# A change to a kernel

A Trainium2 kernel in raw Bass. Each change is traced through the code before it is run; then its result is given, and at the end why.

## The inputs

From the reference program:

~~~python
kernel_name = 'mk_adaln_attn_ffn_d4_seqx_r8_3d57d4'
~~~

The reference program's inputs, by name, type and shape:

~~~text
x: float32 [8, 256, 128]
cond_1024: float32 [8, 128]
fside_Bx1x1024x16_0: float32 [8, 1, 128, 16]
L0_cond_W1: float32 [128, 128]
L0_cond_b1: float32 [128]
L0_cond_W2: float32 [128, 128]
L0_cond_b2: float32 [128]
L0_attn_Wq: float32 [128, 128]
L0_attn_Wk: float32 [128, 32]
L0_attn_Wv: float32 [128, 32]
L0_attn_Wo: float32 [128, 128]
L0_cond2_Wx: float32 [128, 512]
L0_cond2_Wh: float32 [128, 512]
L0_cond2_b: float32 [512]
L0_ffn_weight: float32 [128, 128]
L0_ffn_bias: float32 [128]
L1_attn_w_qkv: float32 [128, 384]
L1_attn_w_proj: float32 [128, 128]
L1_cond2_router_w: float32 [8, 128]
L1_cond2_router_t_w: float32 [8, 128]
L1_cond2_router_bias: float32 [8]
L1_cond2_sw1: float32 [256, 128]
L1_cond2_sw3: float32 [256, 128]
L1_cond2_sw2: float32 [128, 256]
L1_cond2_rw1: float32 [8, 64, 128]
L1_cond2_rw2: float32 [8, 128, 64]
L1_ffn_Wg: float32 [128, 8]
L1_ffn_W1: float32 [8, 128, 256]
L1_ffn_b1: float32 [8, 256]
L1_ffn_W2: float32 [8, 256, 128]
L1_ffn_b2: float32 [8, 128]
L2_cond_Wx: float32 [128, 512]
L2_cond_Wh: float32 [128, 512]
L2_cond_b: float32 [512]
L2_attn_W_in: float32 [128, 128]
L2_attn_W_k: float32 [256, 128]
L2_attn_W_v: float32 [256, 128]
L2_attn_W_q: float32 [256, 128]
L2_attn_W_beta: float32 [256, 128]
L2_attn_b_beta: float32 [8, 32]
L2_attn_W_out: float32 [128, 256]
L2_cond2_Wx: float32 [128, 128]
L2_cond2_Wh: float32 [128, 128]
L2_cond2_b: float32 [128]
L2_ffn_w_gate: float32 [512, 128]
L2_ffn_w_up: float32 [512, 128]
L2_ffn_w_down: float32 [128, 512]
L3_cond_W: float32 [128, 128]
L3_cond_fc_bias: float32 [128]
L3_attn_Wq: float32 [128, 128]
L3_attn_Wk: float32 [128, 128]
L3_attn_Wv: float32 [128, 128]
L3_attn_Wg: float32 [128, 128]
L3_cond2_Wx: float32 [128, 512]
L3_cond2_Wh: float32 [128, 512]
L3_cond2_b: float32 [512]
L3_ffn_router_w: float32 [8, 128]
L3_ffn_gate_w: float32 [8, 128, 256]
L3_ffn_gate_b: float32 [8, 256]
L3_ffn_up_w: float32 [8, 128, 256]
L3_ffn_up_b: float32 [8, 256]
L3_ffn_down_w: float32 [8, 256, 128]
L3_ffn_down_b: float32 [8, 128]
~~~

## The kernel

This version passes the check below. Parts that the changes do not touch are left out, as marked.

~~~python
from contextlib import ExitStack
import numpy as np
import concourse.bass as bass
from concourse import mybir
F32 = mybir.dt.float32
I32 = mybir.dt.int32
BF16 = mybir.dt.bfloat16
ALU = mybir.AluOpType
ACT = mybir.ActivationFunctionType
AX_X = mybir.AxisListType.X
RMAX = bass.bass_isa.ReduceOp.max
RADD = bass.bass_isa.ReduceOp.add
B, T, D = 8, 256, 128
TOK = B * T
P = 128
CHUNK = 512
NCHUNK = TOK // CHUNK
def high(ap):
    dims = "abcd"[:ap.ndim - 1]
    return ap.bitcast(BF16).rearrange(f"{' '.join(dims)} (n two) -> {' '.join(dims)} two n", two=2)[
        tuple(slice(None) for _ in dims) + (1,)]
STAGE_SEMAPHORES = []
class Memory:
    def __init__(self, nc, stack, tag):
        self.nc, self.stack, self.tag = nc, stack, tag
    def sb(self, name, shape, dt=F32):
        return self.stack.enter_context(self.nc.sbuf_tensor(f"{self.tag}_{name}", shape, dt))
    def ps(self, name, shape, dt=F32):
        return self.stack.enter_context(self.nc.psum_tensor(f"{self.tag}_{name}", shape, dt))
    def sem(self, name):
        sem = self.nc.alloc_semaphore(f"{self.tag}_{name}")
        if self.tag != "main":
            STAGE_SEMAPHORES.append(sem)
        return sem
# ... lines 35 to 37 left out
        def _(pool):
            nc.clear_and_free_semaphores(list(STAGE_SEMAPHORES))
            STAGE_SEMAPHORES.clear()
STEPS_IN_BODY = 4
def lstm_stage(nc, tag, src, dst, wx, wh, bias, h0, ident):
    with ExitStack() as stack:
        mem = Memory(nc, stack, tag)
        xw = mem.sb("xw", [P, T * 4 * B])
        gates = mem.sb("gates", [P, 4 * B])
        both = mem.sb("both", [P, 2 * B])
        half_bias = mem.sb("half_bias", [P, 4])
        w_scaled = mem.sb("w_scaled", [P, 4 * P])
        h_ring = mem.sb("h_ring", [P, STEPS_IN_BODY, B])
        h_rest, h_low = mem.sb("h_rest", [P, B]), mem.sb("h_low", [P, B], BF16)
        w_part = [mem.sb(f"w_part{n}", [P, 4 * P], BF16) for n in range(3)]
        w_rest = mem.sb("w_rest", [P, 4 * P])
        pre = mem.ps("pre", [P, 4, CHUNK])
        acc = mem.ps("acc", [P, 2, CHUNK])
        acc_o = mem.ps("acc_o", [P, 2, CHUNK])
        out_gate = mem.sb("out_gate", [P, B])
        o_psum = mem.sem("o_psum")
        cand_cell, state, tanh_c = gates[:, 2 * B:4 * B], gates[:, 3 * B:4 * B], pre[:, 3, 0:B]
        xw_psum, xw_act, xw_dve = mem.sem("xw_psum"), mem.sem("xw_act"), mem.sem("xw_dve")
        w_split = mem.sem("w_split")
        gates_psum, gates_ready = mem.sem("gates_psum"), mem.sem("gates_ready")
        mul_ready, cell_ready, tanh_ready = mem.sem("mul_ready"), mem.sem("cell_ready"), mem.sem("tanh_ready")
        h_ready, rest_ready, low_ready = mem.sem("h_ready"), mem.sem("rest_ready"), mem.sem("low_ready")
        table_ready, h_saved, bias_ready = mem.sem("table_ready"), mem.sem("h_saved"), mem.sem("bias_ready")
        FIRST, LAST = (0, 1, 3), (2,)
# ... lines 67 to 69 left out
        U = STEPS_IN_BODY
# ... lines 71 to 133 left out
                def split(u, s):
                    h = h_ring[:, u, :]
                    dve.wait_ge(h_ready, s)
                    nc.vector.tensor_tensor(h_rest[:, :], h, high(h), ALU.subtract).then_inc(rest_ready, 1)
                    dve.wait_ge(rest_ready, s)
                    nc.vector.tensor_tensor(h_low[:, :], h_rest[:, :], high(h_rest[:, :]), ALU.subtract).then_inc(low_ready, 1)
# ... lines 140 to 188 left out
SLOTS = 2 * TC
KN_EPS = 1e-6
BH = B // 2
# ... lines 192 to 196 left out
def recurrent_stages(nc, tag, x, y, wx, wh, bias, w_in, w_tok, w_q, beta_bias, w_out, sel_v, mask_r, mask_k, mask_q, mask_l, gate_sel,
                     r_wx, r_wh, r_bias, h0, ident, ident_bf):
    with ExitStack() as stack:
        mem = Memory(nc, stack, tag)
        cand_cell, tanh_c = mem.sb("cand_cell", [P, 2 * B]), mem.sb("tanh_c", [P, B])
        h_ring = mem.sb("h_ring", [P, SLOTS, B])
        h_rest, h_mid, h_low = mem.sb("h_rest", [P, B]), mem.sb("h_mid", [P, B], BF16), mem.sb("h_low", [P, B], BF16)
        w_part = [mem.sb(f"w_part{n}", [P, 4 * P], BF16) for n in range(3)]
        w_rest = mem.sb("w_rest", [P, 4 * P])
# ... lines 206 to 211 left out
        ssq, norm, inv = mem.sb("ssq", [P, HEADS2]), mem.sb("norm", [P, HEADS2]), mem.sb("inv", [P, HEADS2])
# ... lines 213 to 221 left out
        state, beta_s, pre = (mem.sb(n, [P, 4 * P]) for n in ("state", "beta_s", "pre"))
# ... lines 223 to 230 left out
        y_b, x_b = y.rearrange("p (b t) -> p b t", t=T), x.rearrange("p (b t) -> p b t", t=T)
# ... lines 232 to 254 left out
        def steps(wave, lo=0, hi=TC):
            return slice(wave * TC + lo, wave * TC + hi)
        BODIES = NTC + 4
        LSTM_PIECES = {0: (0,), 3: (1,), 4: (2,), 5: (3,)}, {1: (0, 1), 2: (2,), 4: (3,)}
# ... lines 259 to 609 left out
                nc.gpsimd.tensor_copy(w_part[0][:, :], wh).then_inc(s["w_split"], 1)
                pool.wait_ge(s["w_split"], 1)
                nc.gpsimd.tensor_tensor(w_rest[:, :], wh, w_part[0][:, :], ALU.subtract).then_inc(s["w_split"], 1)
                pool.wait_ge(s["w_split"], 2)
                nc.gpsimd.tensor_copy(w_part[1][:, :], w_rest[:, :]).then_inc(s["w_split"], 1)
                pool.wait_ge(s["w_split"], 3)
                nc.gpsimd.tensor_tensor(w_part[2][:, :], w_rest[:, :], w_part[1][:, :], ALU.subtract).then_inc(s["w_split"], 1)
# ... lines 617 to 647 left out
                    nc.vector.tensor_tensor(h_rest[:, :], h, high(h), ALU.subtract).then_inc(s["rest_ready"], 1)
                    dve.wait_ge(s["rest_ready"], n + 2)
                    nc.vector.tensor_tensor(h_low[:, :], h_rest[:, :], high(h_rest[:, :]), ALU.subtract).then_inc(s["low_ready"], 1)
# ... lines 651 to 662 left out
                    nc.vector.tensor_tensor(h_low[:, :], rest, h_mid[:, :], ALU.subtract).then_inc(s["low_ready"], 1)
# ... lines 664 to 735 left out
                nc.vector.tensor_copy(h_ring[:, SLOTS - 1, :], h0).then_inc(s["h_ready"], 1)
# ... lines 737 to 867 left out
NHEAD, HD = 16, 8
QUAD = 32
NQUAD = 4
RUNS = NHEAD // NQUAD
HALF = T // 2
SPAN = HALF + T
# ... lines 874 to 876 left out
    scale = float(HD) ** -0.5
# ... lines 878 to 880 left out
        mem = Memory(nc, stack, tag)
# ... lines 882 to 891 left out
        prob = mem.sb("prob", [P, 2, NQUAD, SPAN])
# ... lines 893 to 941 left out
                    nc.tensor.matmul(m_ps[:, 0:T], wo, heads_t[:, :], start=True, stop=True).then_inc(s["out_psum"], 1)
# ... lines 943 to 1144 left out
                    nc.vector.tensor_tensor(x[:, here(n)], m_ps[:, 0:T], x[:, here(n)], ALU.add).then_inc(s["x_added"], 1)
# ... lines 1146 to 1177 left out
        mem = Memory(nc, stack, tag)
        ps = mem.ps("ps", [P, 2, B])
        z, sig, h, gate = (mem.sb(n, [P, B]) for n in ("z", "sig", "h", "gate"))
        z_psum, sig_ready, z_ready, h_ready = (mem.sem(n) for n in ("z_psum", "sig_ready", "z_ready", "h_ready"))
        gate_psum, gate_ready, factor_ready, done = (mem.sem(n) for n in ("gate_psum", "gate_ready", "factor_ready", "done"))
        with nc.Block() as block:
            @block.tensor
            def _(pe):
                nc.tensor.matmul(ps[:, 0, :], w1, cond, start=True, stop=True).then_inc(z_psum, 1)
                pe.wait_ge(h_ready, 1)
                nc.tensor.matmul(ps[:, 1, :], w2, h[:, :], start=True, stop=True).then_inc(gate_psum, 1)
            @block.scalar
            def _(act):
                act.wait_ge(z_psum, 1)
                nc.scalar.activation(sig[:, :], ps[:, 0, :], ACT.Sigmoid, bias=b1).then_inc(sig_ready, 1)
                act.wait_ge(gate_psum, 1)
                nc.scalar.activation(gate[:, :], ps[:, 1, :], ACT.Sigmoid, bias=b2).then_inc(gate_ready, 1)
            @block.vector
            def _(dve):
                dve.wait_ge(sig_ready, 1)
                nc.vector.tensor_scalar(z[:, :], ps[:, 0, :], b1, None, ALU.add).then_inc(z_ready, 1)
                dve.wait_ge(z_ready, 1)
                nc.vector.tensor_tensor(h[:, :], z[:, :], sig[:, :], ALU.mult).then_inc(h_ready, 1)
                dve.wait_ge(gate_ready, 1)
                nc.vector.tensor_scalar(sig[:, :], gate[:, :], 1.0, None, ALU.add).then_inc(factor_ready, 1)
                dve.wait_ge(factor_ready, 1)
                nc.vector.tensor_tensor(dst.rearrange("p (b t) -> p b t", t=T), x.rearrange("p (b t) -> p b t", t=T),
                                        sig[:, :].unsqueeze(2).broadcast_to([P, B, T]), ALU.mult).then_inc(done, 1)
# ... lines 1206 to 1208 left out
    both = np.stack([cols, np.concatenate([cols[..., half:], cols[..., :half]], -1)], 1)
# ... lines 1210 to 1224 left out
NEXP = 8
TILES = CHUNK // P
FAR = 3.0e38
MAGIC = 1.5 * 2.0 ** 23
def over_experts(ap):
    return ap.unsqueeze(2).broadcast_to([P, TILES, NEXP])
def over_tiles(ap):
    return ap.unsqueeze(1).broadcast_to([P, TILES, NEXP])
def top2(nc, dve, score, rank, buf, one, picked, chain, at):
    best, buf2 = one
# ... lines 1235 to 1245 left out
        last = nc.vector.tensor_tensor(hit, buf, over_experts(best), ALU.is_equal)
# ... lines 1247 to 1257 left out
def expert_stage(nc, tag, src, x, router, w_gate, b_gate, w_up, b_up, w_down, b_down, rank, ident):
    glu = w_up is not None
    with ExitStack() as stack:
        mem = Memory(nc, stack, tag)
        y = mem.sb("y", [P, CHUNK])
        small = {n: mem.sb(n, [P, TILES, NEXP]) for n in ("prob", "buf", "buf2", "picked", "share", "score")}
        best, norm = mem.sb("best", [P, TILES]), mem.sb("norm", [P, TILES])
        prob, buf, buf2, picked, share, score = (small[n][:, :, :] for n in small)
        share_t = mem.sb("share_t", [NEXP, CHUNK])
        sig, part = mem.sb("sig", [P, 2, CHUNK]), mem.sb("part", [P, 2, CHUNK])
        hidden = mem.sb("hidden", [P, 2, 2, CHUNK])
        acc = mem.sb("acc", [P, TILES, P])
        h_ps = mem.ps("h_ps", [P, 4, CHUNK])
        out_ps = mem.ps("out_ps", [P, 2, TILES, P])
        log_ps, turn_ps = mem.ps("log_ps", [P, CHUNK]), mem.ps("turn_ps", [P, CHUNK])
        logits = log_ps[:, 0:TILES * NEXP].rearrange("p (a e) -> p a e", e=NEXP)
# ... lines 1274 to 1278 left out
        with nc.Block() as block:
            @block.gpsimd
            def _(pool):
                pool.sem_inc(s["log_psum"], 1)
                with pool.Fori(0, NCHUNK) as c:
                    pool.wait_ge(s["log_psum"], c + 1)
                    nc.gpsimd.tensor_copy(y[:, :], src[:, bass.ds(c * CHUNK, CHUNK)]).then_inc(s["y_ready"], 1)
            @block.tensor
            def _(pe):
                def first_layer(c, e):
                    here = src[:, bass.ds(c * CHUNK, CHUNK)]
                    for n in range(2):
                        unit = 2 * NEXP * c + 2 * e + n
# ... lines 1292 to 1302 left out
                def second_layer(c, e):
                    pe.wait_ge(s["h_ready"], 2 * NEXP * c + 2 * e + (4 if glu else 2))
                    if e >= 2:
                        pe.wait_ge(s["acc_ready"], TILES * (NEXP * c + e - 1))
                    for a in range(TILES):
                        for n in range(2):
                            last = nc.tensor.matmul(out_ps[:, e % 2, a, :], hidden[:, e % 2, n, a * P:(a + 1) * P],
                                                    w_down[:, e, n, :], start=(n == 0), stop=(n == 1))
                    last.then_inc(s["out_psum"], 1)
# ... lines 1312 to 1340 left out
            def _(act):
                with act.Fori(0, NCHUNK) as c:
                    act.wait_ge(s["exp_in"], c + 1)
                    nc.scalar.activation(prob, score, ACT.Exp).then_inc(s["exp_ready"], 1)
                    for e in range(NEXP):
                        for n in range(2):
                            unit = 2 * NEXP * c + 2 * e + n
                            act.wait_ge(s["h_psum"], unit + 1)
                            if glu:
                                nc.scalar.activation(sig[:, n, :], h_ps[:, 2 * n, :], ACT.Sigmoid,
                                                     bias=b_gate[:, e, n:n + 1]).then_inc(s["sig_ready"], 1)
                            else:
                                if e >= 2:
                                    act.wait_ge(s["out_psum"], NEXP * c + e - 1)
                                nc.scalar.activation(hidden[:, e % 2, n, :], h_ps[:, 2 * (e % 2) + n, :], ACT.Relu,
                                                     bias=b_gate[:, e, n:n + 1]).then_inc(s["h_ready"], 1)
            @block.vector
            def _(dve):
                dve.sem_inc(s["x_added"], 1)
                if glu:
                    dve.sem_inc(s["h_ready"], 2)
                chain = s["chain"]
                def route(c):
# ... lines 1364 to 1367 left out
                    nc.vector.tensor_tensor(score, logits, over_experts(best[:, :]), ALU.subtract).then_inc(s["exp_in"], 1)
# ... lines 1369 to 1380 left out
                    if glu:
                        nc.vector.tensor_tensor(buf, prob, picked, ALU.mult).then_inc(chain, 1)
                        dve.wait_ge(chain, at + 1)
                        nc.vector.tensor_reduce(norm[:, :], buf, AX_X, ALU.add).then_inc(chain, 1)
                        dve.wait_ge(chain, at + 2)
                        nc.vector.tensor_scalar(norm[:, :], norm[:, :], 1e-9, None, ALU.add).then_inc(chain, 1)
                        dve.wait_ge(chain, at + 3)
                        nc.vector.reciprocal(best[:, :], norm[:, :]).then_inc(chain, 1)
                        dve.wait_ge(chain, at + 4)
                        nc.vector.tensor_tensor(share, buf, over_experts(best[:, :]), ALU.mult).then_inc(s["share_ready"], 1)
                        nc.vector.sem_inc(chain, 1)
                    else:
                        nc.vector.tensor_tensor(share, prob, picked, ALU.mult).then_inc(s["share_ready"], 1)
                        nc.vector.sem_inc(chain, 1)
                def turned_shares(c):
                    dve.wait_ge(s["share_psum"], c + 1)
                    nc.vector.tensor_copy(share_t[:, :], turn_ps[0:NEXP, :]).then_inc(s["share_t_ready"], 1)
                def output_biases(c):
                    dve.wait_ge(s["bias_psum"], c + 1)
                    nc.vector.tensor_copy(acc[:, :, :].rearrange("p a d -> p (a d)"), log_ps[:, :]).then_inc(s["bias_ready"], 1)
                def hidden_layer(c, e):
                    for n in range(2):
                        unit = 2 * NEXP * c + 2 * e + n
                        dve.wait_ge(s["sig_ready"], unit + 1)
                        nc.vector.scalar_tensor_tensor(part[:, n, :], h_ps[:, 2 * n, :], b_gate[:, e, n:n + 1],
                                                       sig[:, n, :], ALU.add, ALU.mult).then_inc(s["part_ready"], 1)
                        dve.wait_ge(s["part_ready"], unit + 1)
                        if e >= 2:
                            dve.wait_ge(s["out_psum"], NEXP * c + e - 1)
                        nc.vector.scalar_tensor_tensor(hidden[:, e % 2, n, :], h_ps[:, 2 * n + 1, :],
                                                       b_up[:, e, n:n + 1], part[:, n, :], ALU.add,
                                                       ALU.mult).then_inc(s["h_ready"], 1)
                def add_expert(c, e):
                    dve.wait_ge(s["out_psum"], NEXP * c + e + 1)
                    if e == 0:
                        dve.wait_ge(s["bias_ready"], c + 1)
                    else:
                        dve.wait_ge(s["acc_ready"], TILES * (NEXP * c + e))
                    for a in range(TILES):
                        nc.vector.scalar_tensor_tensor(acc[:, a, :], out_ps[:, e % 2, a, :], share[:, a, e:e + 1],
                                                       acc[:, a, :], ALU.mult, ALU.add).then_inc(s["acc_ready"], 1)
                with dve.Fori(0, NCHUNK) as c:
                    route(c)
                    if glu:
                        hidden_layer(c, 0)
                    turned_shares(c)
                    if glu:
                        hidden_layer(c, 1)
                    output_biases(c)
                    for e in range(NEXP):
                        if glu and 1 <= e < NEXP - 1:
                            hidden_layer(c, e + 1)
                        add_expert(c, e)
# ... lines 1434 to 1439 stand in the diff
        cond_w = mem.sb("cond_w", [P, B, NEXP])
        t_bias = mem.sb("t_bias", [P, B, NEXP])
        y = mem.sb("y", [P, CHUNK])
        small = {n: mem.sb(n, [P, TILES, NEXP]) for n in ("prob", "buf", "buf2", "picked", "share", "score")}
        prob, buf, buf2, picked, share, score = (small[n][:, :, :] for n in small)
        best, norm, have, even = (mem.sb(n, [P, TILES]) for n in ("best", "norm", "have", "even"))
        sig, part = mem.sb("sig", [P, 2, CHUNK]), mem.sb("part", [P, 2, CHUNK])
        shared = mem.sb("shared", [P, 2, CHUNK])
        routed = mem.sb("routed", [P, NEXP // 2, CHUNK])
        acc = mem.sb("acc", [P, TILES, P])
        h_ps = mem.ps("h_ps", [P, 4, CHUNK])
        out_ps = mem.ps("out_ps", [P, 2, TILES, P])
        log_ps, turn_ps = mem.ps("log_ps", [P, CHUNK]), mem.ps("turn_ps", [P, CHUNK])
        logits = log_ps[:, 0:TILES * NEXP].rearrange("p (a e) -> p a e", e=NEXP)
        names = ("cond_w_ready", "t_psum", "t_bias_ready", "y_ready", "log_psum", "chain", "score_in", "prob_ready",
                 "s_psum", "sig_ready", "part_ready", "shared_ready", "r_psum", "routed_ready", "out_psum", "acc_ready",
                 "turn_psum", "dst_ready")
        s = {n: mem.sem(n) for n in names}
        ROUTE = TOP2_OPS + 9
        with nc.Block() as block:
            @block.gpsimd
            def _(pool):
                pool.sem_inc(s["log_psum"], 1)
                with pool.Fori(0, NCHUNK) as c:
                    pool.wait_ge(s["log_psum"], c + 1)
                    nc.gpsimd.tensor_copy(y[:, :], src[:, bass.ds(c * CHUNK, CHUNK)]).then_inc(s["y_ready"], 1)
            @block.tensor
            def _(pe):
# ... lines 1468 to 1470 left out
                with pe.Fori(0, NCHUNK) as c:
                    here = src[:, bass.ds(c * CHUNK, CHUNK)]
# ... lines 1473 to 1475 left out
                    last.then_inc(s["log_psum"], 1)
# ... lines 1477 to 1488 left out
                    last.then_inc(s["out_psum"], 1)
# ... lines 1490 to 1504 left out
            def _(act):
                with act.Fori(0, NCHUNK) as c:
# ... lines 1507 to 1515 left out
                    nc.scalar.activation(dst[:, bass.ds(c * CHUNK, CHUNK)], turn_ps[:, :], ACT.Identity,
                                         scale=1.0 / 3.0).then_inc(s["dst_ready"], 1)
            @block.vector
            def _(dve):
# ... lines 1520 to 1527 left out
                def route(c):
# ... lines 1529 to 1568 left out
                    nc.vector.tensor_copy(acc[:, :, :], out_ps[:, 0, :, :]).then_inc(s["acc_ready"], TILES)
# ... lines 1570 to 1578 left out
        mem = Memory(nc, stack, tag)
# ... lines 1580 to 1587 left out
        ps = mem.ps("ps", [P, NCHUNK, CHUNK])
        sizes_ready, all_ready, chain = mem.sem("sizes_ready"), mem.sem("all_ready"), mem.sem("chain")
# ... lines 1590 to 1592 left out
            def _(pool):
                pool.wait_ge(sizes_ready, 2)
                nc.gpsimd.partition_all_reduce(most_all[:, :], most[:, :], P, RMAX).then_inc(all_ready, 1)
                nc.gpsimd.partition_all_reduce(size_all[:, :], size[:, :], P, RADD).then_inc(all_ready, 1)
# ... lines 1597 to 1626 left out
            def _(pe):
                pe.wait_ge(chain, 10)
                for c in range(NCHUNK):
                    nc.tensor.matmul(ps[:, c, :], wq[:, :], xq[:, c * CHUNK:(c + 1) * CHUNK],
                                     start=True, stop=True).then_inc(out_psum, 1)
# ... lines 1632 to 1868 left out
            def _(act):
                nc.scalar.activation(size[:, :, :], xb, ACT.Abs).then_inc(size_ready, 1)
                act.wait_ge(p_ready, 1)
                nc.scalar.activation(p[:, :, :], p[:, :, :], ACT.Exp, scale=2.0).then_inc(exp_ready, 1)
# ... lines 1873 to 1920 left out
            def _(pe):
                with pe.Fori(0, B // 2) as i:
                    for u in range(2):
                        b = i * 2 + u
                        here = x[:, bass.ds(b * T, T)]
                        pe.wait_ge(z_ready, b + 1)
                        nc.tensor.matmul(z_ps[:, u, 0:T], v_all, here, start=True, stop=True).then_inc(z_psum, 1)
                        pe.wait_ge(dst_ready, b + 1)
                        nc.tensor.matmul(y_ps[:, u, 0:T], w, here, start=True, stop=False)
                        pe.wait_ge(z_ready, b + 3)
                        nc.tensor.matmul(y_ps[:, u, 0:T], u_all, z[:, u, :], start=False, stop=True).then_inc(y_psum, 1)
            @block.vector
            def _(dve):
                nc.vector.tensor_scalar(bias[:, :], cond, fc_bias, None, ALU.add).then_inc(bias_ready, 1)
                dve.sem_inc(z_ready, 2)
                dve.sem_inc(y_psum, 2)
                with dve.Fori(0, B // 2) as i:
                    for u in range(2):
                        b = i * 2 + u
                        dve.wait_ge(z_psum, b + 1)
                        dve.wait_ge(y_psum, b + 1)
                        nc.vector.tensor_scalar(z[:, u, :], z_ps[:, u, 0:T], pick[:, bass.ds(b, 1)], None,
                                                ALU.mult).then_inc(z_ready, 1)
            @block.scalar
            def _(act):
                act.sem_inc(dst_ready, 2)
                act.wait_ge(bias_ready, 1)
                with act.Fori(0, B // 2) as i:
                    for u in range(2):
                        b = i * 2 + u
                        act.wait_ge(y_psum, b + 3)
                        nc.scalar.activation(dst[:, bass.ds(b * T, T)], y_ps[:, u, 0:T], ACT.Gelu,
                                             bias=bias[:, bass.ds(b, 1)]).then_inc(dst_ready, 1)
# ... lines 1954 to 2235 left out
def packs(i):
# ... lines 2237 to 2242 left out
    base = {
# ... lines 2244 to 2248 left out
        "rank": np.tile(np.arange(NEXP, 0, -1, dtype=np.float32), (P, 1)),
# ... lines 2250 to 2278 left out
    l3 = {
# ... lines 2280 to 2292 left out
def packed(pack):
    total = sum(int(np.prod(a.shape[1:])) for a in pack.values())
    whole = np.zeros((P, total), np.float32)
# ... lines 2296 to 2302 left out
def views(buffer, places):
    letters = "abc"
    out = {}
    for name, (at, shape) in places.items():
        part = buffer[0:shape[0], at:at + int(np.prod(shape[1:]))]
        if len(shape) > 2:
            dims = letters[:len(shape) - 1]
            part = part.rearrange(f"p ({' '.join(dims)}) -> p {' '.join(dims)}", **dict(zip(dims, shape[1:])))
        out[name] = part
    return out
def program(nc, dram, out, places, first=0, last=8):
    STAGE_SEMAPHORES.clear()
    with ExitStack() as stack:
# ... lines 2316 to 2327 left out
        l1, l3 = views(odd_buf, places["l1"]), views(odd_buf, places["l3"])
        run_mask = base["run_mask"]
        ident, ones, rank, cond = base["ident"], base["ones"], base["rank"], base["cond"]
# ... lines 2331 to 2336 left out
                def _(pool):
                    if STAGE_SEMAPHORES:
                        nc.clear_and_free_semaphores(list(STAGE_SEMAPHORES))
                        STAGE_SEMAPHORES.clear()
                @block.sync
                def _(sp):
                    for dst, src, name in load:
                        sp.dma_start(dst, src).then_inc(loaded[name], 16)
                    if need:
                        sp.wait_ge(loaded[need[0]], 16 * need[1])
# ... lines 2347 to 2350 left out
            def _(dve):
                nc.vector.tensor_copy(ident_bf, ident)
                nc.vector.tensor_copy(mask_bf, base["mask"])
                nc.vector.tensor_copy(mask_t_bf, base["mask_t"])
# ... lines 2355 to 2366 left out
        if first <= 3 < last:
            routed_cond_stage(nc, "l1r", x, y, cond, l1["r_w"], l1["r_t"], l1["r_b"], l1["sw1"], l1["sw3"], l1["sw2"],
                              l1["rw1"], l1["rw2"], rank, ones, ident)
            expert_stage(nc, "l1f", y, x, l1["f_r"], l1["f_w1"], l1["f_b1"], None, None, l1["f_w2"], l1["f_b2"], rank, ident)
        between([(odd_buf[:, 0:widths["l3"]], dram["l3"], "l3")], ("l2", 1))
        if first <= 4 < last:
            recurrent_stages(nc, "l2r", x, y, l2["wx"], l2["wh"], l2["b"], l2["w_in"], l2["w_tok"], l2["w_q"],
                             l2["beta_bias"], l2["w_out"], l2["sel_v"], l2["mask_r"], l2["mask_k"], l2["mask_q"],
                             l2["mask_l"], l2["gate_sel"], l2["r_wx"], l2["r_wh"], l2["r_b"], cond, ident, ident_bf)
        decay_buf = mem.sb("decay", [P, RUNS, NQUAD, T + HALF])
        decay = decay_buf[:, :, :, :]
        between([(decay, dram["decay"], "decay")])
        if first <= 5 < last:
            bit_ffn_stage(nc, "l2f", y, x, l2["f_w"], ident, ident_bf)
        between((), ("l3", 1))
        between((), ("decay", 1))
        if first <= 6 < last:
# ... lines 2384 to 2392 stand in the diff
                sp.dma_start(out, x).then_inc(stored, 16)
                sp.wait_ge(stored, 16)
def host_arrays(inputs):
    i = {name: np.asarray(a) for name, a in inputs.items()}
    layers, decay = packs(i)
    arrays, places = {"x": np.ascontiguousarray(i["x"].transpose(2, 0, 1).reshape(D, TOK))}, {}
    for name, pack in layers.items():
        arrays[name], places[name] = packed(pack)
    arrays["decay"] = np.ascontiguousarray(decay)
    return arrays, places
def kernel(**inputs):
# ... lines 2404 to 2413 left out
~~~

## The check

Each version is built for the chip and then run in the instruction-level simulator with its race detector on. The run must end, and the outputs must be finite and agree with the reference within bounds. A version can fail by a data race, a semaphore race, a deadlock, NaN or inf, wrong values, a read of memory that it has not written, or a refusal by the build. The simulator fills memory that was never written with NaN and refuses most reads of bytes that still belong to an earlier tile. The race detector takes semaphore waits and drains, with what follows from them, as order. Queue order serves between TensorE's matmuls and transposes, except in the row-tile case below; on another engine it does not order a compute instruction's write after an earlier compute instruction's read, whatever the distance. It also counts as data races, when nothing orders them, two engines on one PSUM bank and 32-partition quadrant, reads included; two matmuls from different row tiles of one tiling mode into one bank and quadrant; and two Pool instructions in which different Q7 cores both read or both write the same 16 partitions, the cores being counted from each operand's start partition. A wait on an engine's compute instruction covers its earlier compute instructions. Most reads of SBUF or PSUM bytes last written under another tensor's name are refused, padding included.

## Change 1, to the kernel above

~~~diff
--- before.py
+++ after.py
@@ -1434,6 +1434,360 @@
                     dve.wait_ge(s["turn_psum"], c + 1)
                     here = x[:, bass.ds(c * CHUNK, CHUNK)]
                     nc.vector.tensor_tensor(here, turn_ps[:, :], here, ALU.add).then_inc(s["x_added"], 1)
+LW = 16
+LWAVES = T // LW
+IFG = 3 * LW * B
+def lstm_expert_stage(nc, tag, x, hs, wx, wh, bias, h0, router, w_gate, b_gate, w_up, b_up, w_down, b_down, rank, ident):
+    with ExitStack() as stack:
+        mem = Memory(nc, stack, tag)
+        gates, both = mem.sb("gates", [P, 4 * B]), mem.sb("both", [P, 2 * B])
+        state, tanh_c, out_gate = gates[:, 3 * B:4 * B], mem.sb("tanh_c", [P, B]), mem.sb("out_gate", [P, B])
+        half_bias, bias_wide = mem.sb("half_bias", [P, 4]), mem.sb("bias_wide", [P, CHUNK])
+        h_ring = mem.sb("h_ring", [P, 2 * LW, B])
+        h_rest, h_low = mem.sb("h_rest", [P, B]), mem.sb("h_low", [P, B], BF16)
+        w_scaled, w_rest = mem.sb("w_scaled", [P, 4 * P]), mem.sb("w_rest", [P, 4 * P])
+        w_part = [mem.sb(f"w_part{n}", [P, 4 * P], BF16) for n in range(3)]
+        wx_half = mem.sb("wx_half", [P, 4 * P])
+        small = {n: mem.sb(n, [P, TILES, NEXP]) for n in ("prob", "buf", "buf2", "picked", "share", "score")}
+        best, norm = mem.sb("best", [P, TILES]), mem.sb("norm", [P, TILES])
+        prob, buf, buf2, picked, share, score = (small[n][:, :, :] for n in small)
+        share_t = mem.sb("share_t", [NEXP, CHUNK])
+        silu, hidden = mem.sb("silu", [P, 2, CHUNK]), mem.sb("hidden", [P, 2, 2, CHUNK])
+        acc = mem.sb("acc", [P, TILES, P])
+        bank = [mem.ps(f"bank{n}", [P, CHUNK]) for n in range(2)]
+        gate_ps, up_ps = mem.ps("gate_ps", [P, 2, CHUNK]), mem.ps("up_ps", [P, 2, CHUNK])
+        out_ps = mem.ps("out_ps", [P, 2, TILES, P])
+        logits = out_ps[:, 0, 0, 0:TILES * NEXP].rearrange("p (a e) -> p a e", e=NEXP)
+        whole = [out_ps[:, k, :, :].rearrange("p a d -> p (a d)") for k in range(2)]
+        names = ("bias_half", "bias_wide_ready", "w_split", "wx_ready", "opened", "biased", "table_ready", "gates_psum", "o_psum",
+                 "gates_ready", "o_ready", "mul_ready", "cell_ready", "tanh_ready", "h_ready", "rest_ready", "low_ready", "saved",
+                 "log_psum", "exp_in", "exp_ready", "chain", "share_ready", "share_psum", "share_t_ready", "down_bias_psum", "acc_set",
+                 "gate_psum", "up_psum", "silu_ready", "hid_ready", "out_psum", "acc_ready", "turn_psum", "x_added")
+        s = {n: mem.sem(n) for n in names}
+        x_b = x.rearrange("p (b t) -> p b t", t=T)
+        FIRST, OUT_GATE = (0, 1, 3), 2
+        QUARTER_STEPS = T // NCHUNK
+        MOE_STEPS = 56
+        FIRST_BLOCK, BLOCK = 3, 6
+        CHAIN = 21
+        BIAS_STEPS, INPUT_STEPS = (1, 2), (4, 6, 8, 10)
+        def ifg(n, lo=0, hi=3):
+            w, m = divmod(n, LW)
+            return bank[w % 2][:, (3 * m + lo) * B:(3 * m + hi) * B]
+        def o_gate(n):
+            w, m = divmod(n, LW)
+            return bank[1 - w % 2][:, IFG + m * B:IFG + (m + 1) * B]
+        def experts_at(n):
+            c, q = divmod(n, QUARTER_STEPS)
+            return (c - 1, q) if c >= 1 and q < MOE_STEPS else None
+        def tokens(c, a=None):
+            lo, hi = (c * CHUNK, (c + 1) * CHUNK) if a is None else (c * CHUNK + a * P, c * CHUNK + (a + 1) * P)
+            return hs[:, lo:hi]
+        with nc.Block() as block:
+            @block.gpsimd
+            def _(pool):
+                nc.gpsimd.tensor_scalar(w_scaled[:, 0:3 * P], wh[:, 0:3 * P], 0.25, None, ALU.mult).then_inc(s["w_split"], 1)
+                nc.gpsimd.tensor_scalar(w_scaled[:, 3 * P:4 * P], wh[:, 3 * P:4 * P], 0.5, None, ALU.mult).then_inc(s["w_split"], 1)
+                pool.wait_ge(s["w_split"], 2)
+                nc.gpsimd.tensor_copy(w_part[0][:, :], w_scaled[:, :]).then_inc(s["w_split"], 1)
+                pool.wait_ge(s["w_split"], 3)
+                nc.gpsimd.tensor_tensor(w_rest[:, :], w_scaled[:, :], w_part[0][:, :], ALU.subtract).then_inc(s["w_split"], 1)
+                pool.wait_ge(s["w_split"], 4)
+                nc.gpsimd.tensor_copy(w_part[1][:, :], w_rest[:, :]).then_inc(s["w_split"], 1)
+                pool.wait_ge(s["w_split"], 5)
+                nc.gpsimd.tensor_tensor(w_part[2][:, :], w_rest[:, :], w_part[1][:, :], ALU.subtract).then_inc(s["w_split"], 1)
+                for w in range(LWAVES):
+                    pool.wait_ge(s["h_ready"], (w + 1) * LW + 1)
+                    nc.gpsimd.tensor_scalar(hs[:, w * LW * B:(w + 1) * LW * B],
+                                            h_ring[:, w % 2 * LW:(w % 2 + 1) * LW, :].rearrange("p t b -> p (t b)"), 0.5, None,
+                                            ALU.mult).then_inc(s["saved"], 1)
+            @block.tensor
+            def _(pe):
+                def inputs(w, at):
+                    g = (FIRST + (OUT_GATE,))[at]
+                    if w >= 1:
+                        pe.wait_ge(s["o_ready"], (w - 1) * LW + INPUT_STEPS[at] + 1)
+                    pe.wait_ge(s["biased"], 2 * w + (2 if at == 3 else 1))
+                    if at < 3:
+                        into = bank[w % 2][:, 0:IFG].rearrange("p (t g b) -> p g t b", g=3, b=B)[:, at, :, :]
+                    else:
+                        into = bank[1 - w % 2][:, IFG:CHUNK].rearrange("p (t b) -> p t b", b=B)
+                    nc.tensor.matmul(into, wx_half[:, g * P:(g + 1) * P], x_b[:, :, w * LW:(w + 1) * LW].rearrange("p b t -> p t b"),
+                                     start=False, stop=False, skip_group_check=True)
+                def step_products(n):
+                    w, m = divmod(n, LW)
+                    h_parts = high(h_ring[:, (n - 1) % (2 * LW), :]), high(h_rest[:, :]), h_low[:, :]
+                    if m == BIAS_STEPS[1] + 1 and w + 1 < LWAVES:
+                        pe.wait_ge(s["biased"], 2 * (w + 1) + 2)
+                    for k in range(3):
+                        pe.wait_ge(s[("h_ready", "rest_ready", "low_ready")[k]], n + 1)
+                        for at, g in enumerate(FIRST):
+                            for part in range(3 - k):
+                                last = nc.tensor.matmul(ifg(n, at, at + 1), w_part[part][:, g * P:(g + 1) * P], h_parts[k],
+                                                        start=False, stop=(k == 2), skip_group_check=True)
+                    last.then_inc(s["gates_psum"], 1)
+                    if m == BIAS_STEPS[0] + 1 and w + 1 < LWAVES:
+                        pe.wait_ge(s["biased"], 2 * (w + 1) + 1)
+                    for k in range(3):
+                        for part in range(3 - k):
+                            last = nc.tensor.matmul(o_gate(n), w_part[part][:, OUT_GATE * P:(OUT_GATE + 1) * P], h_parts[k],
+                                                    start=False, stop=(k == 2), skip_group_check=True)
+                    last.then_inc(s["o_psum"], 1)
+                def first_layer(c, e, n, which):
+                    unit = 2 * (NEXP * c + e) + n
+                    if which == 0:
+                        if unit >= 2:
+                            pe.wait_ge(s["silu_ready"], unit - 1)
+                        nc.tensor.matmul(gate_ps[:, n, :], w_gate[:, e, n * P:(n + 1) * P], tokens(c), start=True,
+                                         stop=True).then_inc(s["gate_psum"], 1)
+                    else:
+                        if unit >= 2:
+                            pe.wait_ge(s["hid_ready"], unit - 1)
+                        nc.tensor.matmul(up_ps[:, n, :], w_up[:, e, n * P:(n + 1) * P], tokens(c), start=True,
+                                         stop=True).then_inc(s["up_psum"], 1)
+                def second_layer(c, e, part):
+                    pe.wait_ge(s["hid_ready"], 2 * (NEXP * c + e + 1))
+                    if e == 0:
+                        pe.wait_ge(s["exp_in"], c + 1)
+                    elif e == 1:
+                        pe.wait_ge(s["acc_set"], c + 1)
+                    else:
+                        pe.wait_ge(s["acc_ready"], 2 * (NEXP * c + e - 1))
+                    for a in (2 * part, 2 * part + 1):
+                        for n in range(2):
+                            last = nc.tensor.matmul(out_ps[:, e % 2, a, :], hidden[:, e % 2, n, a * P:(a + 1) * P],
+                                                    w_down[:, e, n, :], start=(n == 0), stop=(n == 1))
+                    last.then_inc(s["out_psum"], 1)
+                def experts(c, q):
+                    if q == 0:
+                        pe.wait_ge(s["saved"], (c + 1) * QUARTER_STEPS // LW)
+                        if c >= 1:
+                            pe.wait_ge(s["x_added"], c)
+                        for a in range(TILES):
+                            last = nc.tensor.matmul(logits[:, a, :], tokens(c, a), router, start=True, stop=True)
+                        last.then_inc(s["log_psum"], 1)
+                    if q == 9:
+                        pe.wait_ge(s["share_ready"], c + 1)
+                        for a in range(TILES):
+                            last = nc.tensor.transpose(whole[1][0:NEXP, a * P:(a + 1) * P], share[:, a, :], ident)
+                        last.then_inc(s["share_psum"], 1)
+                    if q == 11:
+                        pe.wait_ge(s["share_t_ready"], c + 1)
+                        for a in range(TILES):
+                            last = nc.tensor.matmul(out_ps[:, 1, a, :], share_t[:, a * P:(a + 1) * P], b_down, start=True, stop=True)
+                        last.then_inc(s["down_bias_psum"], 1)
+                    e, at = divmod(q - FIRST_BLOCK, BLOCK)
+                    if 0 <= e < NEXP and at < 4:
+                        first_layer(c, e, at // 2, at % 2)
+                    if 1 <= e < NEXP and at >= 4:
+                        second_layer(c, e - 1, at - 4)
+                    if e == NEXP and at < 2:
+                        second_layer(c, NEXP - 1, at)
+                    if q == 54:
+                        pe.wait_ge(s["acc_ready"], 2 * NEXP * (c + 1))
+                        for a in range(TILES):
+                            last = nc.tensor.transpose(out_ps[:, 0, a, :], acc[:, a, :], ident)
+                        last.then_inc(s["turn_psum"], 1)
+                pe.wait_ge(s["wx_ready"], 2)
+                for k in range(2):
+                    last = nc.tensor.matmul(bank[k][:, :], wx_half[:, 0:P], x[:, 0:CHUNK], start=True, stop=True, skip_group_check=True)
+                last.then_inc(s["opened"], 1)
+                for at in range(4):
+                    inputs(0, at)
+                pe.wait_ge(s["w_split"], 6)
+                for n in range(T):
+                    step_products(n)
+                    w, m = divmod(n, LW)
+                    if w + 1 < LWAVES:
+                        for at in range(4):
+                            if m == INPUT_STEPS[at]:
+                                inputs(w + 1, at)
+                    if experts_at(n):
+                        experts(*experts_at(n))
+                for q in range(MOE_STEPS):
+                    experts(NCHUNK - 1, q)
+            @block.scalar
+            def _(act):
+                def write_bias(w, which):
+                    if which == 0:
+                        nc.scalar.activation(bank[w % 2][:, 0:IFG], bias_wide[:, 0:IFG], ACT.Identity).then_inc(s["biased"], 1)
+                    else:
+                        nc.scalar.activation(bank[1 - w % 2][:, IFG:CHUNK], bias_wide[:, IFG:CHUNK], ACT.Identity).then_inc(s["biased"], 1)
+                def experts(c, q):
+                    e, at = divmod(q - FIRST_BLOCK, BLOCK)
+                    if 0 <= e < NEXP and at in (1, 3):
+                        n = at // 2
+                        unit = 2 * (NEXP * c + e) + n
+                        act.wait_ge(s["gate_psum"], unit + 1)
+                        if unit >= 2:
+                            act.wait_ge(s["hid_ready"], unit - 1)
+                        nc.scalar.activation(silu[:, n, :], gate_ps[:, n, :], ACT.Silu, bias=b_gate[:, e, n:n + 1]).then_inc(s["silu_ready"], 1)
+                    if q == 2:
+                        act.wait_ge(s["exp_in"], c + 1)
+                        nc.scalar.activation(prob, score, ACT.Exp).then_inc(s["exp_ready"], 1)
+                act.wait_ge(s["opened"], 1)
+                act.wait_ge(s["bias_wide_ready"], 4)
+                for which in range(2):
+                    write_bias(0, which)
+                act.wait_ge(s["cell_ready"], 1)
+                nc.scalar.activation(tanh_c[:, :], state, ACT.Silu).then_inc(s["table_ready"], 1)
+                act.wait_ge(s["table_ready"], 1)
+                for n in range(T):
+                    w, m = divmod(n, LW)
+                    act.wait_ge(s["gates_psum"], n + 1)
+                    nc.scalar.activation(gates[:, 0:3 * B], ifg(n), ACT.Tanh).then_inc(s["gates_ready"], 1)
+                    act.wait_ge(s["o_psum"], n + 1)
+                    nc.scalar.activation(out_gate[:, :], o_gate(n), ACT.Tanh).then_inc(s["o_ready"], 1)
+                    act.wait_ge(s["cell_ready"], n + 2)
+                    nc.scalar.activation(tanh_c[:, :], state, ACT.Tanh, scale=0.5).then_inc(s["tanh_ready"], 1)
+                    if w + 1 < LWAVES and m in BIAS_STEPS:
+                        write_bias(w + 1, BIAS_STEPS.index(m))
+                    if experts_at(n):
+                        experts(*experts_at(n))
+                for q in range(MOE_STEPS):
+                    experts(NCHUNK - 1, q)
+            @block.vector
+            def _(dve):
+                chain = s["chain"]
+                def split(n):
+                    h = h_ring[:, n % (2 * LW), :]
+                    dve.wait_ge(s["h_ready"], n + 2)
+                    nc.vector.tensor_tensor(h_rest[:, :], h, high(h), ALU.subtract).then_inc(s["rest_ready"], 1)
+                    dve.wait_ge(s["rest_ready"], n + 2)
+                    nc.vector.tensor_tensor(h_low[:, :], h_rest[:, :], high(h_rest[:, :]), ALU.subtract).then_inc(s["low_ready"], 1)
+                def route(c, part):
+                    at = CHAIN * c
+                    if part == 0:
+                        dve.wait_ge(s["log_psum"], c + 1)
+                        nc.vector.tensor_reduce(best[:, :], logits, AX_X, ALU.max).then_inc(chain, 1)
+                        dve.wait_ge(chain, at + 1)
+                        nc.vector.tensor_tensor(score, logits, over_experts(best[:, :]), ALU.subtract).then_inc(s["exp_in"], 1)
+                    if part == 1:
+                        dve.wait_ge(s["exp_ready"], c + 1)
+                        nc.vector.tensor_reduce(norm[:, :], prob, AX_X, ALU.add).then_inc(chain, 1)
+                        dve.wait_ge(chain, at + 2)
+                        nc.vector.reciprocal(best[:, :], norm[:, :]).then_inc(chain, 1)
+                        dve.wait_ge(chain, at + 3)
+                        nc.vector.tensor_tensor(prob, prob, over_experts(best[:, :]), ALU.mult).then_inc(chain, 1)
+                        dve.wait_ge(chain, at + 4)
+                        nc.vector.tensor_copy(score, prob).then_inc(chain, 1)
+                    if part == 2:
+                        dve.wait_ge(chain, at + 5)
+                        nc.vector.tensor_reduce(best[:, :], score, AX_X, ALU.max).then_inc(chain, 1)
+                        dve.wait_ge(chain, at + 6)
+                        nc.vector.tensor_tensor(buf, score, over_experts(best[:, :]), ALU.is_equal).then_inc(chain, 1)
+                        dve.wait_ge(chain, at + 7)
+                        nc.vector.tensor_tensor(buf, buf, over_tiles(rank), ALU.mult).then_inc(chain, 1)
+                        dve.wait_ge(chain, at + 8)
+                        nc.vector.tensor_reduce(best[:, :], buf, AX_X, ALU.max).then_inc(chain, 1)
+                    if part == 3:
+                        dve.wait_ge(chain, at + 9)
+                        nc.vector.tensor_tensor(picked, buf, over_experts(best[:, :]), ALU.is_equal).then_inc(chain, 1)
+                        dve.wait_ge(chain, at + 10)
+                        nc.vector.scalar_tensor_tensor(score, picked, -FAR, score, ALU.mult, ALU.add).then_inc(chain, 1)
+                        dve.wait_ge(chain, at + 11)
+                        nc.vector.tensor_reduce(best[:, :], score, AX_X, ALU.max).then_inc(chain, 1)
+                        dve.wait_ge(chain, at + 12)
+                        nc.vector.tensor_tensor(buf, score, over_experts(best[:, :]), ALU.is_equal).then_inc(chain, 1)
+                    if part == 4:
+                        dve.wait_ge(chain, at + 13)
+                        nc.vector.tensor_tensor(buf, buf, over_tiles(rank), ALU.mult).then_inc(chain, 1)
+                        dve.wait_ge(chain, at + 14)
+                        nc.vector.tensor_reduce(best[:, :], buf, AX_X, ALU.max).then_inc(chain, 1)
+                        dve.wait_ge(chain, at + 15)
+                        nc.vector.tensor_tensor(buf2, buf, over_experts(best[:, :]), ALU.is_equal).then_inc(chain, 1)
+                        dve.wait_ge(chain, at + 16)
+                        nc.vector.tensor_tensor(picked, picked, buf2, ALU.add).then_inc(chain, 1)
+                    if part == 5:
+                        dve.wait_ge(chain, at + 17)
+                        nc.vector.tensor_tensor(buf, prob, picked, ALU.mult).then_inc(chain, 1)
+                        dve.wait_ge(chain, at + 18)
+                        nc.vector.tensor_reduce(norm[:, :], buf, AX_X, ALU.add).then_inc(chain, 1)
+                        dve.wait_ge(chain, at + 19)
+                        nc.vector.tensor_scalar(norm[:, :], norm[:, :], 1e-9, None, ALU.add).then_inc(chain, 1)
+                        dve.wait_ge(chain, at + 20)
+                        nc.vector.reciprocal(best[:, :], norm[:, :]).then_inc(chain, 1)
+                        dve.wait_ge(chain, at + 21)
+                        if c >= 1:
+                            dve.wait_ge(s["share_psum"], c)
+                        nc.vector.tensor_tensor(share, buf, over_experts(best[:, :]), ALU.mult).then_inc(s["share_ready"], 1)
+                def hidden_layer(c, e, n):
+                    unit = 2 * (NEXP * c + e) + n
+                    dve.wait_ge(s["silu_ready"], unit + 1)
+                    dve.wait_ge(s["up_psum"], unit + 1)
+                    if unit >= 4:
+                        dve.wait_ge(s["out_psum"], unit - 2 - n)
+                    nc.vector.scalar_tensor_tensor(hidden[:, e % 2, n, :], up_ps[:, n, :], b_up[:, e, n:n + 1], silu[:, n, :], ALU.add,
+                                                   ALU.mult).then_inc(s["hid_ready"], 1)
+                def add_expert(c, e, part):
+                    dve.wait_ge(s["out_psum"], 2 * (NEXP * c + e) + part + 1)
+                    if e == 0:
+                        dve.wait_ge(s["acc_set"], c + 1)
+                    else:
+                        dve.wait_ge(s["acc_ready"], 2 * (NEXP * c + e - 1) + part + 1)
+                    for a in (2 * part, 2 * part + 1):
+                        last = nc.vector.scalar_tensor_tensor(acc[:, a, :], out_ps[:, e % 2, a, :], share[:, a, e:e + 1],
+                                                              acc[:, a, :], ALU.mult, ALU.add)
+                    last.then_inc(s["acc_ready"], 1)
+                def experts(c, q):
+                    if 1 <= q <= 4:
+                        route(c, q - 1)
+                    if q in (6, 8):
+                        route(c, 4 + (q - 6) // 2)
+                    e, at = divmod(q - FIRST_BLOCK, BLOCK)
+                    if 0 <= e < NEXP and at in (2, 4):
+                        hidden_layer(c, e, (at - 2) // 2)
+                    if q == 10:
+                        dve.wait_ge(s["share_psum"], c + 1)
+                        if c >= 1:
+                            dve.wait_ge(s["down_bias_psum"], c)
+                        nc.vector.tensor_copy(share_t[:, :], whole[1][0:NEXP, :]).then_inc(s["share_t_ready"], 1)
+                    if q == 12:
+                        dve.wait_ge(s["down_bias_psum"], c + 1)
+                        if c >= 1:
+                            dve.wait_ge(s["turn_psum"], c)
+                        nc.vector.tensor_copy(acc[:, :, :].rearrange("p a d -> p (a d)"), whole[1]).then_inc(s["acc_set"], 1)
+                    if 1 <= e < NEXP and at == 5:
+                        add_expert(c, e - 1, 0)
+                    if 2 <= e <= NEXP and at == 0:
+                        add_expert(c, e - 2, 1)
+                    if q in (52, 53):
+                        add_expert(c, NEXP - 1, q - 52)
+                    if q == 55:
+                        dve.wait_ge(s["turn_psum"], c + 1)
+                        here = x_b[:, :, c * QUARTER_STEPS:(c + 1) * QUARTER_STEPS].rearrange("p b t -> p t b")
+                        nc.vector.tensor_tensor(here, whole[0].rearrange("p (t b) -> p t b", b=B), here, ALU.add).then_inc(s["x_added"], 1)
+                nc.vector.tensor_scalar(wx_half[:, 0:3 * P], wx[:, 0:3 * P], 0.5, None, ALU.mult).then_inc(s["wx_ready"], 1)
+                nc.vector.tensor_copy(wx_half[:, 3 * P:4 * P], wx[:, 3 * P:4 * P]).then_inc(s["wx_ready"], 1)
+                nc.vector.tensor_scalar(half_bias[:, 0:3], bias[:, 0:3], 0.5, None, ALU.mult).then_inc(s["bias_half"], 1)
+                nc.vector.tensor_copy(half_bias[:, 3:4], bias[:, 3:4]).then_inc(s["bias_half"], 1)
+                dve.wait_ge(s["bias_half"], 2)
+                for at, g in enumerate(FIRST):
+                    nc.vector.tensor_copy(bias_wide[:, 0:IFG].rearrange("p (t g b) -> p g t b", g=3, b=B)[:, at, :, :],
+                                          half_bias[:, g:g + 1].unsqueeze(2).broadcast_to([P, LW, B])).then_inc(s["bias_wide_ready"], 1)
+                nc.vector.tensor_copy(bias_wide[:, IFG:CHUNK].rearrange("p (t b) -> p t b", b=B),
+                                      half_bias[:, OUT_GATE:OUT_GATE + 1].unsqueeze(2).broadcast_to([P, LW, B])).then_inc(s["bias_wide_ready"], 1)
+                nc.vector.memset(state, 0.0).then_inc(s["cell_ready"], 1)
+                nc.vector.tensor_scalar(h_ring[:, 2 * LW - 1, :], h0, 2.0, None, ALU.mult).then_inc(s["h_ready"], 1)
+                split(-1)
+                for n in range(T):
+                    dve.wait_ge(s["gates_ready"], n + 1)
+                    nc.vector.scalar_tensor_tensor(both[:, :], gates[:, 0:2 * B], 1.0, gates[:, 2 * B:4 * B], ALU.add,
+                                                   ALU.mult).then_inc(s["mul_ready"], 1)
+                    dve.wait_ge(s["mul_ready"], n + 1)
+                    nc.vector.scalar_tensor_tensor(state, both[:, B:2 * B], 0.5, both[:, 0:B], ALU.mult,
+                                                   ALU.add).then_inc(s["cell_ready"], 1)
+                    dve.wait_ge(s["tanh_ready"], n + 1)
+                    if n % LW == 0 and n >= 2 * LW:
+                        dve.wait_ge(s["saved"], n // LW - 1)
+                    nc.vector.scalar_tensor_tensor(h_ring[:, n % (2 * LW), :], out_gate[:, :], 1.0, tanh_c[:, :], ALU.add,
+                                                   ALU.mult).then_inc(s["h_ready"], 1)
+                    if n + 1 < T:
+                        split(n)
+                    if experts_at(n):
+                        experts(*experts_at(n))
+                for q in range(MOE_STEPS):
+                    experts(NCHUNK - 1, q)
 def routed_cond_stage(nc, tag, src, dst, cond, router, router_t, router_bias, sw1, sw3, sw2, rw1, rw2, rank, ones, ident):
     with ExitStack() as stack:
         mem = Memory(nc, stack, tag)
@@ -2384,9 +2738,8 @@
             low_rank_cond_stage(nc, "l3c", x, y, l3["c_w"], l3["u_all"], l3["v_all"], l3["pick"], l3["c_b"], cond)
             retention_stage(nc, "l3a", y, x, l3["wq"], l3["wk"], l3["wv"], l3["wg"], l3["cos"], l3["sin"], decay, l3["head_mean"], run_mask)
         if first <= 7 < last:
-            lstm_stage(nc, "l3r", x, y, l3["wx"], l3["wh"], l3["b"], cond, ident)
-            expert_stage(nc, "l3f", y, x, l3["f_r"], l3["f_wg"], l3["f_bg"], l3["f_wu"], l3["f_bu"], l3["f_wd"], l3["f_bd"],
-                         rank, ident)
+            lstm_expert_stage(nc, "l3r", x, y, l3["wx"], l3["wh"], l3["b"], cond, l3["f_r"], l3["f_wg"], l3["f_bg"], l3["f_wu"],
+                              l3["f_bu"], l3["f_wd"], l3["f_bd"], rank, ident)
         with nc.Block() as block:
             @block.sync
             def _(sp):
~~~

### Trace

**Step 1, hunks.**
- Hunk 1 adds `LW`, `LWAVES`, `IFG` and `lstm_expert_stage`. The stage has its own SBUF buffers and five PSUM tensors: two one-bank `bank` tensors, plus `gate_ps`, `up_ps` and `out_ps` of two banks each. It has 35 semaphores and loops for Pool, PE, ACT and DVE.
- Hunk 2 swaps the calls to `lstm_stage` and `expert_stage` in layer 3 for the new stage, with `hs` = `y`.

**Step 2, space.** PSUM takes 1+1+2+2+2 = 8 banks of 2 KiB, exactly what exists. `out_ps` `[P, 2, TILES, P]` has TILES·P = 512 fp32 per first index, so `out_ps[:, k]` is one whole bank. SBUF growth is a few tens of KiB, and the total cannot be formed from the printed lines.

**Step 3, recurrence arithmetic.** Are the halved scales consistent? The ring starts as `h0` times 2.0. Recurrent weights are 0.25 for the three sigmoid gates and 0.5 for the candidate. `both` = (tanh+1)·(cand, state) gives 2i·g and 2f·state, and `state` = 0.5·2f·state + 2i·g, so state holds 2c. `tanh_c` uses `scale=0.5`, and the new h is (1+o)·tanh, which is 2h. Pool saves it times 0.5. The arithmetic agrees.

**Step 4, gate banks.** Do ACT and PE meet on one bank?
- Wave w puts i, f, g in `bank[w % 2]` and o in the other bank.
- At n=0 PE writes bank 0 and increments `gates_psum` to 1. ACT reads bank 0 while PE writes o into bank 1, and ACT reads that after `o_psum` ≥ 1. PE returns to bank 0 only after `h_ready` ≥ 2, which follows `tanh_ready`.
- Bias for wave 1: at n=1 ACT writes bank 1, and PE's next bank 1 write (o at m=2) waits `biased` ≥ 3. At n=2 ACT writes bank 0, and PE's i, f, g at m=3 wait `biased` ≥ 4.
- `inputs(1, 0)` at m=4 waits `o_ready` ≥ 5, so ACT has left bank 1.

These orders hold. The opening matmuls use `start=True` over all 512 columns of both banks, so every written bit is set before ACT writes the bias. The PSUM page says ACT writes leave those bits alone, so later matmuls without a start add onto the bias.

**Step 5, ring and save.** `h_ready` reaches n+2 after step n. Pool waits (w+1)·16+1: 17 for w=0, written by n=15. At n=32 DVE waits `saved` ≥ 1 before it reuses slot 0, and at n=240 it waits `saved` ≥ 14. `h_rest` and `h_low` are rewritten after `tanh_ready`, which ACT reaches after `o_psum`, so PE has read them. This closes.

**Step 6, routing.** At c=0, q=0 (n=64) PE waits `saved` ≥ 4 and writes `logits` in bank 0 of `out_ps`. DVE waits `log_psum` ≥ 1. `chain` runs to 21 per chunk: 1 in part 0, 3 in part 1, 4 each in parts 2 to 4 minus nothing (1+3+4+4+4 = 16), and 4 more in part 5. That makes 20, while part 5 waits `at + 21`.

**Step 7, recount of step 6.** Part 0: `chain` 1 (the subtract uses `exp_in`). Part 1: reduce 2, reciprocal 3, mult 4, copy 5, which is four, not three. Part 2: 6 to 9. Part 3: 10 to 13. Part 4: 14 to 17. Part 5: 18 to 21. The total is 21 = `CHAIN`, so no hang arises here.

**Step 8, first layer and hidden.** Unit u uses `gate_ps[:, n]`, one bank each. PE waits `silu_ready` ≥ u-1 before it rewrites, and ACT waits `hid_ready` ≥ u-1 before it rewrites `silu`. For u=4, DVE waits `out_psum` ≥ 2, both halves of expert 0, before it overwrites `hidden[:, 0]`. This is ordered.

**Step 9, second layer against accumulation.** `second_layer` is now cut into two parts, each with its own `last.then_inc(s["out_psum"], 1)`. Both parts write `out_ps[:, e % 2, a, :]`: tiles 0 and 1 in part 0, tiles 2 and 3 in part 1. By step 2 all four tiles share one bank. Is PE's part 1 ordered with DVE's read of part 0?

Take c=0, expert 0.
- PE: block e=1 starts at q=9. At q=13 (n=77) `second_layer(0, 0, 0)` runs and raises `out_psum` to 1. At q=14 (n=78), after `step_products(78)`, `second_layer(0, 0, 1)` writes tiles 2 and 3. Its waits are `hid_ready` ≥ 2 and `exp_in` ≥ 1; neither mentions `acc_ready`.
- DVE: at q=14, `at == 5` calls `add_expert(0, 0, 0)`. It waits `out_psum` ≥ 2·0+0+1 = 1 and `acc_set` ≥ 1, then reads tiles 0 and 1 of the same bank.

`out_psum` ≥ 1 covers only part 0. Can the recurrence order the pair instead? DVE at n=78 has waited `gates_ready` ≥ 79 and `tanh_ready` ≥ 79, which rest on `gates_psum` and `o_psum` at 79. Both are raised by PE before it issues part 1, so they cover nothing after `o_psum`. In the other direction, PE's part 1 waits only for `hid_ready` 2 and `exp_in` 1, both from earlier DVE instructions. No path joins the two in either direction.

**Step 10, does disjoint memory excuse it?** Tiles 0 and 1 and tiles 2 and 3 are different columns, but all 128 partitions are used. The Trainium skill's PSUM page says TensorE writing while VectorE reads one bank and quadrant collides even at disjoint columns. The check counts that pair as a data race.

A middle trip repeats it: expert 3 uses bank 1, with part 1 and `add_expert(c, 3, 0)` both at `at == 5` and DVE waiting only `out_psum` ≥ 16c+7. For the last expert, part 1 is at q=52, the same q as `add_expert(c, 7, 0)`. In the tail no recurrence spaces them at all.

**Step 11, remaining places.** `add_expert(c, e, 1)` waits `out_psum` +2, and PE's next write of that bank waits `acc_ready` for both halves. The turn at q=54 waits `acc_ready` ≥ 16(c+1), and DVE's `x` add waits `turn_psum`. The `x` slices that it writes were consumed by `inputs` of earlier waves. No DVE instruction has two PSUM inputs. No deadlock shows: PE's `experts` at q waits only for DVE, ACT and Pool work of earlier steps.

**Step 12, weighing.** Values would probably agree, and no build limit is visibly crossed. The unordered pair of step 9 exists on every schedule, first at n=78 of this stage. The forecast is a data race on an `out_ps` bank between PE's second half and DVE's read of the first half.

Verdict before the run: it fails with a data race (chance of passing: 7 in 100).

### Result

The version failed with a data race.

~~~text
PsumBankConflict: PSUM bank conflict (core 0): DVE READ(l3r_out_ps) and the earlier PE WRITE(l3r_out_ps) both use PSUM bank 6, partitions 0-31, and nothing orders them: the earlier instruction is PE instruction #23247 and engine DVE is only synchronized with PE instructions through #23243.
Prior Instruction I-36979 :  PE Matmult out=[dt.float32@l3r_out_ps_set+384:[[1024, 128], [1, 128]]] in=[dt.float32@main_odd_layers_set+7605:[[9653, 128], [1, 128]], dt.float32@l3r_hidden_set+896:[[2048, 128], [1, 128]]] start_tensor_calc=False stop_tensor_calc=True tile_size=(128, 128) tile_position=(0, 0)  update:S[l3r_out_psum]++1
Current Instruction I-45226 : DVE TensorScalarPtr wait:S[l3r_acc_set]>=1 out=[dt.float32@l3r_acc_set:[[512, 128], [1, 128]]] in=[dt.float32@l3r_out_ps_set:[[1024, 128], [1, 128]], dt.float32@l3r_share_set:[[32, 128], [1, 1]], dt.float32@l3r_acc_set:[[512, 128], [1, 128]]] op0=AluOpType.mult reverse0=False op1=AluOpType.add reverse1=False apply_transpose=False is_tensor_scalar_addr=False is_scalar_tensor_tensor=True is_tensor_tensor_scan=False negate_second_output=False 
~~~

## Trying a fix

Step 9 found it: DVE's I-45226 is add_expert(0, 0, 0), synchronized through PE #23243, the last matmul of part 0. PE's I-36979, #23247, writes offset 384, tile 3 of part 1. The read has to wait for both halves' `out_psum` increments, for every expert.

~~~diff
--- before.py
+++ after.py
@@ -1721,5 +1721,5 @@
                                                    ALU.mult).then_inc(s["hid_ready"], 1)
                 def add_expert(c, e, part):
-                    dve.wait_ge(s["out_psum"], 2 * (NEXP * c + e) + part + 1)
+                    dve.wait_ge(s["out_psum"], 2 * (NEXP * c + e + 1))
                     if e == 0:
                         dve.wait_ge(s["acc_set"], c + 1)
~~~

Both reads now follow all eight matmuls of their expert, and PE returns to that bank only after `acc_ready` counts both halves. The new wait meets PE's part 1 at the same q, 14 for expert 0 and 52 for expert 7. That part needs only earlier DVE work, so no deadlock appears. No space or count changes. Later chunks and the tail had not been judged by the message, which leaves a small risk of a hidden fault. Chance of passing: 90 in 100.

The patched version passed the check.

The pass confirms that making `add_expert` wait for both halves removes the conflict, in later chunks and the tail too; it was not run on a chip. The patch cures the fault and gives up the overlap of DVE's first read with PE's second half. No other printed place needs mending. "#23243, the last matmul of part 0" is false: `step_products(78)` runs between the parts, so #23243 is likely its last output-gate product. "The read has to wait for both halves" is too strict: the pair would also be ordered if PE's part 1 waited for DVE's read of part 0.

## Why change 1 failed

The PSUM page of the Trainium skill decides: a TensorE write against a VectorE read on one bank and quadrant raises `PSUM_COLLISION`, disjoint columns included, and the colliding reader mostly gets wrong data. On hardware the run is at fault whenever the two overlap in time. The old `expert_stage` was protected by one increment after all four tiles and a wait of `NEXP * c + e + 1`.

The trace in hindsight. Step 9 decided it, and step 10's point about disjoint columns holds.

Step 6 is false in "3 in part 1" and "That makes 20": part 1 raises `chain` four times and the total is 1+4+4+4+4+4 = 21, which step 7 put right. The counts of 35 semaphores, q=13 and q=14, 16c+7 and q=52 recompute.

Step 2's "SBUF growth is a few tens of KiB" is false as well: the new stage's buffers come to about 29 KiB per partition, while the `lstm_stage` that it replaces held 32 KiB in `xw` alone. Step 2's SBUF total was left open; both versions were built and run, which settles it.

Step 11's claim of no deadlock is borne out for the patched version, whose stage ran to its end. Its values agree with the reference; step 12's "Values would probably agree" was not tested for the failing version itself.

To carry over. When a change splits a group of matmuls that share one PSUM bank into parts with their own semaphore counts, check each part against every access by another engine to that bank in the same 32-partition quadrants, whichever columns it touches: either the access waits for the part, or the part waits for the access.
